# A change to a kernel

A Trainium2 kernel in raw Bass. Each change is traced through the code before it is run; then its result is given, and at the end why.

## The inputs

From the reference program:

~~~python
kernel_name = 'mk_decoder_preln_d1_seqx_r8_20c5a9'
~~~

The reference program's inputs, by name, type and shape:

~~~text
x: float32 [8, 128, 128]
ctx_1024: float32 [8, 128, 128]
L0_attn_Wq: float32 [128, 128]
L0_attn_Wk: float32 [128, 128]
L0_attn_Wv: float32 [128, 128]
L0_attn_Wo: float32 [128, 128]
L0_attn_log_c: float32 []
L0_attn_log_beta: float32 []
L0_xattn_igate_kernel: float32 [384, 4]
L0_xattn_igate_bias: float32 [4]
L0_xattn_fgate_kernel: float32 [384, 4]
L0_xattn_fgate_bias: float32 [4]
L0_xattn_outnorm_scale: float32 [128]
L0_ffn_router_w: float32 [8, 128]
L0_ffn_gate_w: float32 [8, 128, 256]
L0_ffn_gate_b: float32 [8, 256]
L0_ffn_up_w: float32 [8, 128, 256]
L0_ffn_up_b: float32 [8, 256]
L0_ffn_down_w: float32 [8, 256, 128]
L0_ffn_down_b: float32 [8, 128]
~~~

## The kernel

This version passes the check below. Parts that the changes do not touch are left out, as marked.

~~~python
import numpy as np
import concourse.bass as bass
from concourse import mybir
from contextlib import ExitStack
B, S, D = 8, 128, 128
NT = B * S
H, DH = 16, 8
XH, XD = 4, 32
E, F, FC = 8, 256, 2
CB = 4
NCH = B // CB
CT = CB * S
PB = 2
NP = B // PB
PT_ = PB * S
ACT_AT = {(13, 1): [("front", 0, 0)], (14, 2): [("front", 0, 2)], (22, 1): [("back", 0, 8)], (22, 2): [("outs", 7)],
          (28, 1): [("back", 1, 6)], (29, 2): [("back", 1, 7)], (32, 1): [("back", 1, 8)]}
DVE_AT = {(9, 5): [("stat", 0)], (10, 4): [("stat", 1)], (12, 4): [("stat", 2)], (13, 3): [("stat", 3)],
          (13, 7): [("front", 0, 1)],
          (22, 1): [("back", 0, 9)], (23, 1): [("late", 0), ("late", 1)], (24, 0): [("late", 2)],
          (24, 1): [("late", 3), ("late", 4), ("late", 5)], (25, 0): [("late", 6)],
          (25, 1): [("late", 7), ("late", 8)], (26, 1): [("late", 9), ("late", 10)], (27, 0): [("late", 11)],
          (27, 1): [("late", 12), ("late", 13), ("back", 1, 5)], (28, 1): [("back", 1, 6)],
          (29, 1): [("back", 1, 7)], (30, 1): [("back", 1, 8)], (36, 2): [("back", 1, 9)]}
PE_AT = {(13, 5): [("front", 0, 1), ("of_context", 0)], (14, 6): [("of_rows", 0)],
         (22, 1): [("back", 0, 8), ("outs", 7), ("back", 0, 9)], (28, 1): [("back", 1, 5)],
# ... lines 27 to 33 stand in the diff
M0 = NU + 6
WS = 3
LOWS = 2 * NCH
UW = 640
ST = S // 4
# ... lines 39 to 50 left out
B_ID = 0
# ... lines 52 to 57 left out
B_TOT = B_NSEL + CB
# ... lines 59 to 67 left out
def constants():
    c = np.zeros((128, C_TOT), np.float32)
    p = np.arange(128)
    d = p // 4 % DH
# ... lines 72 to 93 left out
    for part in range(3):
        b[8 * part:8 * part + 8, B_SEL:B_SEL + 8] = np.eye(8)
        for q, block in enumerate(BLOCKS[2:]):
            at = B_SEL2 + q * S
            for strip, j, w in block:
                b[8 * part + 2 * strip + j, at:at + w] = 1.0
# ... lines 100 to 109 left out
def head_rows():
    p = np.arange(128)
    return (8 * (p // 32 % 2) + 2 * (p % 4) + p // 64) * DH + p // 4 % DH
def stack_rows():
    return np.ones((3, 4 * PB, S), np.float32).astype(mybir.dt.np(mybir.dt.bfloat16))
def decoder_layer(nc, x, ctx, ctx_t, wq_t, wk_t, wv_t, wo_t, log_c, log_beta, gates_k, gates_b,
# ... lines 116 to 121 left out
    with es:
        def sb(name, shape, dt=fp32):
            return es.enter_context(nc.sbuf_tensor(name, shape, dt))
# ... lines 125 to 130 left out
        def sem(name):
            return es.enter_context(nc.semaphore(name))
        q_dram = nc.dram_tensor("q_split", [NP, 4, SLOTS, DH, 4, PT_], bf16, kind="Internal").ap()
        k_dram = nc.dram_tensor("k_split", [NP, SLOTS, 2, 2, DH, 4, PT_], bf16, kind="Internal").ap()
        n_dram = nc.dram_tensor("n_split", [NP, 2, 2, DH, 4, PT_], bf16, kind="Internal").ap()
        cf = sb("cf", [128, C_TOT])
        cb = sb("cb", [128, B_TOT], bf16)
        ident = cf[:, C_ID:C_ID + 128]
        ident_b = cb[:, B_ID:B_ID + 128]
        headblk = cf[:, C_BLK:C_BLK + 128]
        col = lambda k, p=slice(0, 128): cf[p, C_COL + k:C_COL + k + 1]
        x_sb = sb("x_sb", [128, B, D])
# ... lines 143 to 150 left out
        ctx_sb = sb("ctx_sb", [128, B, D])
        acc = ctx_sb
        ctx1 = sb("ctx1", [128, B, XH, XD + 1])
# ... lines 154 to 182 left out
        nsl = sb("nsl", [128, NCH, CT], bf16)
        vab = sb("vab", [128, B, 2, 4, 72])
        sk_, sn_ = ([sb(f"{n}{k}", [128, 4 * PB, 2, S], bf16) for k in range(2)] for n in ("stk", "stn"))
        sq_ = [sb(f"stq{k}", [128, 4, PT_], bf16) for k in range(2)]
# ... lines 187 to 203 left out
        o_sb = sb("o_sb", [128, H, DH + 1])
        o_rec = sb("o_rec", [128, H])
        o_n = sb("o_n", [128, PB, H, DH])
# ... lines 207 to 228 left out
        wts = sb("wts", [128, B, E])
# ... lines 230 to 236 left out
        hT = over(dist_mem, [128, 4, CT], at=4 * NT)
        yw = over(dist_mem, [128, CB, D], at=NT)
        P1 = es.enter_context(nc.psum_tensor("P1", [128, 2, 512], fp32))
        P2 = es.enter_context(nc.psum_tensor("P2", [128, 2, 512], fp32))
        P3 = es.enter_context(nc.psum_tensor("P3", [128, 2, 512], fp32))
# ... lines 242 to 248 stand in the diff
                 "x1_done gt_done causal_done nmT_full t_full pv_done oT_full wo_full g_full pre_done l1p_done "
                 "lf_done cs_full aT_done ar_full rm_done rx_done rt_full em_done enm_done ex_full dT_done cT_done hs_done hr_done lg_full "
                 "lg_done re_done rexp_done wts_done wT_full wT_done bias_full acc_done xhl_done w_ready "
                 "whi_done gu_full sil_done h_done y_full y_done added qk_full par_ln o_rec_done nm0_done nm1_done "
                 "qk2_full hh_full hvar_done xhi_done wg_done xblk_zero passed blk_done "
                 "zeroed zeroed_n v_spread").split()
        sm = {n: sem(n) for n in names}
        x_in = [sem(f"x_in{c}") for c in range(NCH)]
        stored = [sem(f"stored{p}") for p in range(NP)]
        stack_in = [sem(f"stack_in{k}") for k in range(2)]
        P1f, P2f, P3f = (P[:, :, :].rearrange("p a n -> p (a n)")[:, 0:UW] for P in (P1, P2, P3))
        block = es.enter_context(nc.Block())
        class At:
# ... lines 262 to 267 left out
            def there(self):
                return self.i is not None or 0 <= self.k < NU
            def n(self, more=0):
                v = self.k + more
                if self.i is None:
# ... lines 273 to 275 left out
            def batch(self, more=0):
                v = 2 * (self.k // 4) + (self.k % 2) + more
                if self.i is None:
# ... lines 279 to 283 left out
        def wait(eng, name, n):
            if n is None or (isinstance(n, int) and n <= 0):
                return
            eng.wait_ge(sm[name], n)
# ... lines 288 to 301 left out
        MV = ("mv0_done", "mv1_done", "mv2_done")
        def chunk(t, c):
            return t[:, c * CB:(c + 1) * CB]
        def tok(t, c, b=None):
            return t[:, c * CT:(c + 1) * CT] if b is None else t[:, c * CT + b * S:c * CT + (b + 1) * S]
        def wide(t, *shape):
            return t.broadcast_to(list(shape))
        def load_stack(sp, bp, k, first=False):
# ... lines 310 to 315 stand in the diff
                sp.dma_start(sq_[k][half[j], :, :].rearrange("p g t -> p (g t)"), q).then_inc(stack_in[k], 16)
            if first:
                sp.wait_ge(sm["k0_stored"], 16)
            for j in range(2):
# ... lines 320 to 326 stand in the diff
                sp.dma_start(sn_[k][last, :, j, :], norms).then_inc(stack_in[k], 16)
        def joint_bank(t):
            return PO[:, 384:512] if t.k == NU - 1 else PM[:, 0:128]
        def top_bank(t):
            return P2[0:24, 1, 0:64] if t.k in (NU - 3, NU - 2, NU - 1) and t.i is None else PM[0:24, 0:64]
        def front_banks(c):
            return (P1[:, 0, :], P1[:, 1, :]) if c == 0 else (P3[:, 0, :], P3[:, 1, :])
        def rows_bank(c):
            return PM[:, :] if c == 0 else P3[:, 0, :]
        def exp_bank(m):
            return P1[:, m % 2, :] if m < CB else P3[:, 0, :]
# ... lines 338 to 344 stand in the diff
            return (PO[:, :], PO[:, :]) if c == 0 else (P3[:, 0, :], P3[:, 1, :])
        def y_bank(z, b):
            if z < 2 * E - 1:
                return PO[:, b * D:(b + 1) * D]
            return (PM[:, 0:D], P3[:, 0, 0:D], P3[:, 1, 0:D], PO[:, 0:D])[b]
        @block.sync
        def _(sp):
# ... lines 352 to 359 left out
            sp.dma_start(cb[:, :], const_b).then_inc(sm["cb_in"], 16)
            sp.dma_start(chunk(x_sb, 1), xv[:, CB:B, :]).then_inc(x_in[1], 16)
# ... lines 362 to 371 left out
            for k in range(2):
                for j in range(2):
                    ones = slice(j * HALF + 6 * DH + 3, j * HALF + 6 * DH + 6)
                    sp.dma_start(sn_[k][ones, :, j, :], stack_init).then_inc(sm["stack0"], 16)
            sp.wait_ge(sm["stack0"], 64)
            def store_q(n, done):
                sp.wait_ge(sm["qsplit_done"], n // 2 + 1)
                sp.wait_ge(sm["low_done"], n // 2 * 2 + 2)
                cols = slice(n % 2 * PT_, (n % 2 + 1) * PT_)
                for jk in range(4):
# ... lines 382 to 399 stand in the diff
            store_q(1, stored[1])
            store_kn(1, stored[1], stored[1])
            sp.wait_ge(stored[1], 96)
            next_stack(1, 0)
            store_q(2, stored[2])
            store_kn(2, stored[2], stored[2])
            next_stack(1, 1)
            store_q(3, stored[3])
            store_kn(3, stored[3], stored[3])
# ... lines 409 to 431 left out
        def _(pool):
            link = linker(pool, "chain_p")
            pool.memset(eps_col[:, :], LN_EPS).then_inc(sm["init_done"], 1)
            for k in range(2):
                pool.memset(sn_[k][:, :, :, :].rearrange("p g j t -> p (g j t)").bitcast(fp32), 0.0).then_inc(sm["zeroed_n"], 1)
            link(pool.memset(vab[:, :, :, :, :], 0.0))
            for k in range(2):
                v4 = [vab[:, :, k, n, :].rearrange("p b (h n) -> p b h n", n=DH + 1) for n in range(4)]
                link(pool.memset(v4[0][:, :, :, DH], 1.0))
                link(pool.memset(v4[1][0:96, :, :, DH], 1.0))
                link(pool.memset(v4[2][96:128, :, :, DH], 1.0))
                link(pool.memset(v4[3][0:HALF, :, 0:8:2, DH], 1.0))
                link(pool.memset(v4[3][HALF:128, :, 1:8:2, DH], 1.0))
# ... lines 445 to 448 left out
            for c in range(NCH):
                pool.tensor_copy(split[c][:, 0, 7, :], cb[:, B_SLOT:B_SLOT + 1].to_broadcast([128, CT]))
                pool.tensor_copy(split[c][:, 1, 6, :], cb[:, B_SLOT + 1:B_SLOT + 2].to_broadcast([128, CT]))
# ... lines 452 to 478 left out
            def blocks(c):
                pool.wait_ge(sm["xblk_zero"], 16 * (c + 1))
                pool.wait_ge(sm["xT_done"], NO[1, c] + 1)
                for h in range(XH):
                    r = slice(h * XD, (h + 1) * XD)
# ... lines 484 to 490 left out
            def spread(c):
                pool.wait_ge(sm["v_done"], c + 1)
                rows = slice(c * CB, (c + 1) * CB)
                for k in range(2):
                    v4 = [vab[:, rows, k, n, :].rearrange("p b (h n) -> p b h n", n=DH + 1) for n in range(4)]
                    pool.tensor_copy(v4[1][0:96, :, :, 0:DH], v4[0][0:96, :, :, 0:DH])
                    last = pool.tensor_copy(v4[3][0:HALF, :, 0:8:2, 0:DH], v4[0][0:HALF, :, 0:8:2, 0:DH])
# ... lines 498 to 530 left out
        def _(act):
# ... lines 532 to 544 left out
            def norm_rstd(k, c):
                n = NO[k, c]
                wait(act, "xn_done", CB * (n - 1))
                rstd_start(CB * (c + 1), mv[:, n % 2, :, 1], eps_col[:, :], "r0_done", MV[k],
                           (rs[:, n % 2, 0, :], rs[:, n % 2, 1, :]))
            def evacuate_xT(n, src, dst):
                act.wait_ge(sm["tr_full"], n + 1)
                A(dst, src, ACT.Copy).then_inc(sm["xT_done"], 1)
# ... lines 553 to 557 left out
            for c in range(NCH):
                wait(act, "split_b", 2 * c)
                wait(act, "nrm_full", 2 * c)
                for s in range(2):
# ... lines 562 to 565 left out
                    A(qkf[:, s, :], P1[:, s, :], ACT.Copy, scale=sign).then_inc(sm["qkf_done"], 1)
# ... lines 567 to 571 left out
                for s in range(2):
                    act.wait_ge(sm["nrm_full"], 2 * c + s + 1)
                    bias = {} if s == 0 else {"bias": col(K_C)}
                    A(u0[:, s, :], P2[:, s, :], ACT.Identity, scale=coef[:, :], **bias)
                    A(wn[:, s, :], P2[:, s, :], ACT.Identity, scale=coef[:, :], **bias).then_inc(sm["wn_done"], 1)
                act.wait_ge(sm["v_full"], c + 1)
# ... lines 578 to 587 left out
            def at(s, place):
                stages = dict(front=front, outs=outs, back=back)
# ... lines 590 to 598 left out
            def outputs(x):
                act.wait_ge(sm["oT_full"], x.batch(1))
                wait(act, "wo_full", x.batch())
                A(oT[:, :], joint_bank(x), ACT.Copy).then_inc(sm["oT_done"], 1)
# ... lines 603 to 614 left out
            def step(s):
# ... lines 616 to 631 left out
                if x.ends_batch():
                    outputs(x)
# ... lines 634 to 654 left out
            def front(c, k):
                n = NO[1, c]
                f = [gf[:, c, i, :].rearrange("p (b h) -> p b h", b=CB) for i in range(2)]
                if k == 0:
                    norm_rstd(1, c)
                if k == 2:
                    act.wait_ge(sm["tr_full"], n + 1)
                    A(tok(xT, c), rows_bank(c), ACT.Copy).then_inc(sm["xT_done"], 1)
                if k == 3:
                    act.wait_ge(sm["pre_done"], c + 1)
                    link(A(f[0], gpre[:, c, :, XH:], ACT.Abs))
                    link(A(f[0], f[0], ACT.Exp, scale=-1.0))
                    A(f[0], f[0], ACT.Ln, bias=1.0).then_inc(sm["l1p_done"], 1)
                if k == 4:
                    act.wait_ge(sm["em_done"], c + 1)
                    A(enm[:, c, :], gf[:, c, 3, :], ACT.Exp, scale=-1.0).then_inc(sm["enm_done"], 1)
            def rows(m):
                act.wait_ge(sm["ex_full"], m + 1)
                wait(act, "cT_done", m - 1)
                for h in range(XH):
                    at_ = m % CB * XH + h
                    last = A(dT[:, m % 2, h, :], exp_bank(m)[:, h * S:(h + 1) * S], ACT.Exp,
                             bias=aT[:, m // CB, at_:at_ + 1])
                last.then_inc(sm["dT_done"], 1)
            def outs(m):
                act.wait_ge(sm["hh_full"], m + 1)
                if m == CB:
                    act.wait_ge(sm["hvar_done"], 1)
                    act.wait_ge(sm["hn_done"], 1)
                heads = cross_bank(m)[:, 0:132].rearrange("p (h n) -> p h n", h=XH)
                A(hs[:, m % CB, :, :], heads, ACT.Copy)
                A(hq[:, m % CB * XH:(m % CB + 1) * XH, :], heads[:, :, 0:XD], ACT.Square).then_inc(sm["hs_done"], 1)
            def back(c, k):
                n = NO[2, c]
                if c == 0 and k < 2:
                    some = slice(HG[0][k][0] * XH, HG[0][k][1] * XH)
                    rstd_start(k + 1, hst[:, 2, some], col(K_HEPS), "hr_done", "hvar_done", (hst[:, 3, some], hst[:, 4, some]))
                if k == 2:
                    norm_rstd(2, c)
                if k == 6:
                    evacuate_xT(n, back_banks(c)[0], tok(x3T, c))
                    act.wait_ge(sm["xT_done"], n + 1)
                    A(tok(xhi, c), tok(x3T, c), ACT.Copy).then_inc(sm["xhi_done"], 1)
                if k == 7:
                    act.wait_ge(sm["re_done"], c + 1)
                    e = rt[:, 2, :, :] if c == 0 else PM[:, 228:388].rearrange("p (k b e) -> p k b e", b=CB, e=E)[:, 2, :, :]
                    A(e, rt[:, 1, :, :], ACT.Exp).then_inc(sm["rexp_done"], 1)
                if k == 8:
                    act.wait_ge(sm["wT_full"], c + 1)
                    wait(act, "bias_full", c)
                    A(wtsT[:, :], router_banks(c)[0][0:E, :], ACT.Copy).then_inc(sm["wT_done"], 1)
            def silu(z):
                for f in range(FC):
# ... lines 708 to 710 left out
                    A(sil[:, f, :], (P1, P2)[f][:, 0, :], ACT.Silu, bias=gub[:, 0, one:one + 1]).then_inc(sm["sil_done"], 1)
            def scaled(z):
# ... lines 713 to 715 left out
                for b in range(CB):
                    last = A(yw[:, b, :], PO[:, b * D:(b + 1) * D], ACT.Copy, scale=wts[:, b, z:z + 1])
                last.then_inc(sm["y_done"], 1)
            def tail():
                u = {k: At(None, k) for k in range(NU)}
                exponent(u[12])
                outputs(u[10])
# ... lines 723 to 725 left out
                front(0, 3)
                exponent(u[13])
                tops_taken(u[14])
                outputs(u[11])
                exponent(u[14])
                tops_taken(u[15])
                exponent(u[15])
# ... lines 733 to 747 stand in the diff
                back(0, 0)
# ... lines 749 to 759 stand in the diff
            tail()
            for z in range(2 * E):
                silu(z)
                at(M0 + z, 1)
                if 1 <= z <= E:
# ... lines 765 to 767 left out
        def _(dve):
# ... lines 769 to 792 left out
            def root_step(t, half, r, to=None):
                link(V.tensor_tensor(t, half, r, ALU.mult))
                link(V.tensor_tensor(t, t, r, ALU.mult))
                link(V.scalar_tensor_tensor(r if to is None else to, t, 1.5, r, ALU.add, ALU.mult))
# ... lines 797 to 803 left out
            def norm_rows(n, src, c):
                p = n % 2
                if n != NO[2, 1]:
                    dve.wait_ge(sm["r0_done"], n + 1)
                    refine(mv[:, p, :, 1], LN_EPS, rs[:, p, 1, :], rs[:, p, 2, :], rs[:, p, 4, :])
                wait(dve, "tr_full", n)
                for b in range(CB):
                    V.tensor_scalar(xn[:, b, :], src[:, c * CB + b, :], mv[:, p, b, 0:1], rs[:, p, 4, b:b + 1],
                                    ALU.subtract, ALU.mult).then_inc(sm["xn_done"], 1)
# ... lines 813 to 821 left out
            for c in range(NCH):
                for s in range(2):
# ... lines 824 to 826 left out
                    dve.wait_ge(sm["qkf_done"], 2 * c + s + 1)
# ... lines 828 to 842 left out
                V.tensor_scalar(nsl[:, c, :], ksl[:, :], col(K_M36), None, ALU.mult).then_inc(sm["split_done"], 1)
            def at(s, place):
                stages = dict(front=front, back=back, stat=stat, late=late)
                for stage, *which in DVE_AT.get((s, place), ()):
                    stages[stage](*which)
            def taken(t):
# ... lines 849 to 852 left out
                o = PO[:, bl * 144:(bl + 1) * 144].rearrange("p (h n) -> p h n", n=DH + 1)
                V.tensor_copy(o_sb[:, :, :], o).then_inc(sm["o_copied"], 1)
            def inverted(t):
                dve.wait_ge(sm["o_copied"], t.batch(1))
                V.reciprocal(o_rec[:, :], o_sb[:, :, DH]).then_inc(sm["o_rec_done"], 1)
            def divided(t):
                dve.wait_ge(sm["o_rec_done"], t.batch(1))
                V.tensor_tensor(o_n[:, t.k % 2, :, :], o_sb[:, :, 0:DH],
                                o_rec[:, :].unsqueeze(2).broadcast_to([128, H, DH]), ALU.mult).then_inc(sm["o_done"], 1)
            def residual(t):
                dve.wait_ge(sm["wo_full"], t.batch(1))
                b = bass.ds(t.batch(1) - 1, 1)
                V.tensor_tensor(x1[:, b, :].rearrange("p a d -> p (a d)"), joint_bank(t),
                                x_sb[:, b, :].rearrange("p a d -> p (a d)"), ALU.add).then_inc(sm["x1_done"], 1)
# ... lines 867 to 890 left out
            def lowest(low, part):
                if part == 0:
                    wait(dve, "causal_done", low.n(1))
                    d = dist[:, low.k % 4, :]
                    wait(dve, "nmT_full", low.n(-1))
                    m = nm[:, low.k % 2, 0, :].rearrange("p (s j) -> p s j", j=2)
                    for strip in (3, 2, 1, 0):
                        last = V.tensor_reduce(m[:, strip, :], strip_of(d, strip), AX.X, ALU.min, negate=True)
                    last.then_inc(sm["nm0_done"], 1)
                if part == 1:
                    wait(dve, "nm0_done", low.n(1))
                    V.tensor_tensor(nm[:, low.k % 2, 1, :], nm[:, low.k % 2, 0, :], nm_top[:, low.k % 2, 0:8],
                                    ALU.subtract).then_inc(sm["nm1_done"], 1)
                if part == 2:
                    wait(dve, "nm1_done", low.n(1))
                    V.tensor_tensor(nm[:, low.k % 2, 2, :], nm[:, low.k % 2, 1, :], nm_top[:, low.k % 2, 8:16],
                                    ALU.subtract).then_inc(sm["nm_done"], 1)
# ... lines 908 to 946 left out
            def stat(b):
                p = NO[1, b // CB] % 2
                dve.wait_ge(sm["x1_done"], b + 1)
                link(V.bn_stats(bst[:, p, b % CB, :], x1[:, b, :]))
                V.bn_aggr(mv[:, p, b % CB, :], bst[:, p, b % CB, :]).then_inc(sm["mv1_done"], 1)
            def front(c, k):
# ... lines 953 to 978 left out
                if k == 6:
# ... lines 980 to 989 left out
                    V.tensor_tensor(rblk[:, :, :], tops[:, c, :].unsqueeze(1).broadcast_to(full),
                                    cb[0:80, B_HEAD:B_HEAD + XH].unsqueeze(2).broadcast_to(full), ALU.mult).then_inc(sm["rx_done"], 1)
# ... lines 992 to 994 left out
            def rows(m):
                dve.wait_ge(sm["qk2_full"], m + 1)
                dve.wait_ge(sm["dT_done"], m + 1)
                wait(dve, "hh_full", m - 1)
                V.scalar_tensor_tensor(cT[:, m % 2].rearrange("p h s -> p (h s)"), qk_bank(m), XD ** -0.5,
                                       dT[:, m % 2].rearrange("p h s -> p (h s)"), ALU.mult,
                                       ALU.mult).then_inc(sm["cT_done"], 1)
# ... lines 1002 to 1012 left out
            def denominator(c, g):
# ... lines 1014 to 1016 left out
                dve.wait_ge(sm["hs_done"], CB * c + b1)
# ... lines 1018 to 1028 left out
            def gained(c, g):
                den, st, gain = scratch(c)
                b0, b1, some, _ = group(c, g)
                dve.wait_ge(sm["hs_done"], CB * c + b1)
                V.tensor_tensor(gain[:, some, :].rearrange("p (b h) n -> p b h n", h=XH), hs[:, b0:b1, :, 0:XD],
                                scale_row[:, :].rearrange("p (h n) -> p h n", h=XH).unsqueeze(1).broadcast_to([128, b1 - b0, XH, XD]),
                                ALU.mult).then_inc(sm["hn_done"], 1)
# ... lines 1036 to 1043 left out
            def normed(c, g):
                den, st, gain = scratch(c)
                b0, b1, some, count = group(c, g)
                dve.wait_ge(sm["hn_done"], count)
                link(V.tensor_tensor(gain[:, some, :], gain[:, some, :],
                                     hst[:, 7, some].unsqueeze(2).broadcast_to([128, (b1 - b0) * XH, XD]), ALU.mult))
            def joined(c, g):
                den, st, gain = scratch(c)
                b0, b1, some, _ = group(c, g)
                t = slice(c * CB + b0, c * CB + b1)
                link(V.tensor_tensor(x2[:, t, :], x1[:, t, :], gain[:, some, :].rearrange("p (b h) n -> p b (h n)", h=XH), ALU.add))
# ... lines 1055 to 1062 left out
            def head(c, g, k):
                if k == 0:
                    denominator(c, g)
                if k == 1:
                    variance(c, g)
                if k == 2:
                    gained(c, g)
                if k == 3:
                    head_root(c, g)
                    over_denominator(c, g)
                if k == 4:
                    normed(c, g)
                if k == 5:
                    joined(c, g)
                if k == 6:
                    second_stats(c, g)
            def late(k):
# ... lines 1080 to 1094 left out
                if k == 8:
                    joined(1, 0)
                if k == 9:
                    second_stats(1, 0)
                if k == 10:
                    dve.wait_ge(sm["mv2_done"], 2 * CB)
# ... lines 1101 to 1103 left out
            def back(c, k):
                n = NO[2, c]
                route = [(late_rt if c == 1 and q % 2 == 0 else rt)[:, q, :, :] for q in range(5)]
                if k == 5:
                    norm_rows(n, x2, c)
                if k == 6:
                    dve.wait_ge(sm["xhi_done"], c + 1)
                    V.tensor_tensor(tok(xlo, c), tok(x3T, c), tok(xhi, c), ALU.subtract).then_inc(sm["xhl_done"], 1)
                if k == 7:
                    dve.wait_ge(sm["lg_full"], c + 1)
                    V.tensor_copy(lg[:, :, :], back_banks(c)[1][:, 0:CB * E].rearrange("p (b e) -> p b e", b=CB)).then_inc(sm["lg_done"], 1)
                    dve.wait_ge(sm["lg_done"], c + 1)
                    for b in range(CB):
                        last = V.max(top[:, b, :], lg[:, b, :])
                    link(last)
                    for b in range(CB):
                        V.max_index(topi[:, b, :], top[:, b, :], lg[:, b, :])
                    all_ = [128, CB, E]
                    link(V.tensor_tensor(route[1][:, :, :], lg[:, :, :], top[:, :, 0:1].broadcast_to(all_), ALU.subtract))
                    V.tensor_copy(route[0][:, :, 0:2], topi[:, :, 0:2]).then_inc(sm["re_done"], 1)
                if k == 8:
                    dve.wait_ge(sm["re_done"], c + 1)
                    all_ = [128, CB, E]
                    iota = cf[:, C_IOTA:C_IOTA + CB * E].rearrange("p (b e) -> p b e", b=CB)
                    V.tensor_tensor(route[3][:, :, :], iota, route[0][:, :, 0:1].broadcast_to(all_), ALU.is_equal)
                    link(V.tensor_tensor(route[4][:, :, :], iota, route[0][:, :, 1:2].broadcast_to(all_), ALU.is_equal))
                    link(V.tensor_tensor(route[3][:, :, :], route[3][:, :, :], route[4][:, :, :], ALU.add))
                    dve.wait_ge(sm["rexp_done"], c + 1)
                    link(V.tensor_tensor(route[4][:, :, :], route[2][:, :, :], route[3][:, :, :], ALU.mult))
                    V.tensor_reduce(rsum[:, 0, :], route[2][:, :, :], AX.X, ALU.add)
                    link(V.tensor_reduce(rsum[:, 1, :], route[4][:, :, :], AX.X, ALU.add))
                    link(V.scalar_tensor_tensor(rsum[:, 2, :], rsum[:, 0, :], 1e-9, rsum[:, 1, :], ALU.mult, ALU.add))
                    link(V.reciprocal(rsum[:, 3, :], rsum[:, 2, :]))
                    V.tensor_tensor(chunk(wts, c), route[4][:, :, :], rsum[:, 3, :].unsqueeze(2).broadcast_to(all_), ALU.mult).then_inc(sm["wts_done"], 1)
                if k == 9:
                    dve.wait_ge(sm["bias_full"], c + 1)
                    if c == 1:
                        dve.wait_ge(sm["y_done"], WAIT_BIAS + 1)
                    V.tensor_tensor(chunk(acc, c), chunk(x2 if c == 0 else acc, c), router_banks(c)[1].rearrange("p (b d) -> p b d", b=CB),
                                    ALU.add).then_inc(sm["acc_done"], 1)
            def hidden(z):
                for f in range(FC):
# ... lines 1146 to 1148 left out
                    V.scalar_tensor_tensor(hT[:, z % 2 * 2 + f, :], (P1, P2)[f][:, 1, :], gub[:, 1, one:one + 1],
# ... lines 1150 to 1170 left out
            def tail():
# ... lines 1172 to 1176 left out
                lowest(u[13], 0)
                product(u[15])
                divided(u[11])
                lowest(u[13], 1)
                lowest(u[13], 2)
                far_selection(u[14])
# ... lines 1183 to 1217 stand in the diff
                front(1, 7)
                head(0, 0, 1)
# ... lines 1220 to 1233 stand in the diff
            tail()
            for z in range(2 * E):
                hidden(z)
                at(M0 + z, 1)
                if z > E:
                    weigh(z - 1)
                at(M0 + z, 2)
            weigh(2 * E - 1)
        @block.tensor
        def _(pe):
# ... lines 1244 to 1251 stand in the diff
            pe.wait_ge(sm["wqkv_in"], 48)
            others = wv_sb[:, :].rearrange("p (m q n) -> p m q n", m=8, q=2)[:, :, 1, :]
            for c in range(NCH):
                if c == 0:
                    transpose_rows(NO[0, 0], PM)
                pe.wait_ge(sm["xT_done"], NO[0, c] + 1)
                for s, w in enumerate((wq_sb, wk_sb)):
                    wait(pe, "sq_done", 2 * c)
                    mm(P1[:, s, :], w[:, :], tok(xT, c)).then_inc(sm["qk_full"], 1)
                if c == 0:
                    transpose_rows(NO[0, 1], PM)
                wait(pe, "v_done", c)
                for b in range(CB):
                    mm(P3[:, 0, b * S:(b + 1) * S], tok(xT, c, b), wv_sb[:, :])
                for b in range(CB):
                    mm(P3[HALF:128, 1, b * 64:(b + 1) * 64], tok(xT, c, b)[:, 0:HALF], others)
                wait(pe, "wn_done", 2 * c)
                for s in range(2):
                    pe.wait_ge(sm["sq_done"], 2 * c + s + 1)
                    mm(P2[:, s, :], headblk, qk_sq[:, s, :]).then_inc(sm["nrm_full"], 1)
                for b in range(CB):
                    last = mm(PO[96:128, b * S:(b + 1) * S], tok(xT, c, b)[:, 0:ST], wv_sb[:, :])
                last.then_inc(sm["v_full"], 1)
            def scores(u, P, right, done):
                k, bl = u.k % 4 // 2, u.k % 2
                for strip in (3, 2, 1, 0):
                    for g in range(4):
                        q = sq_[k][:, g, bl * S + strip * ST:bl * S + (strip + 1) * ST]
                        keys = right[k][:, g * PB + bl, :, 0:(strip + 1) * ST]
                        last = mm(strip_of(P[g * ST:(g + 1) * ST, :], strip), q, keys)
                last.then_inc(sm[done], 1)
            def pair_count(u, each):
                m = (u.k // 4 + 1) * each
                return m if u.i is None else u.i * each + m
            def at(s, place):
                stages = dict(front=front, of_context=of_context, of_rows=of_rows, outs=outs, back=back)
                for stage, *which in PE_AT.get((s, place), ()):
                    stages[stage](*which)
            def projected(t):
                pe.wait_ge(sm["oT_done"], t.batch(1))
                mm(joint_bank(t), oT[:, :], wo_sb[:, :]).then_inc(sm["wo_full"], 1)
            def values(t):
                wait(pe, "pT_done", t.n(1))
                k, bl = t.k % 4 // 2, t.k % 2
                b = t.k // 4 * PB + bl
                wait(pe, "v_spread", b // CB + 1)
                if t.k % 4 in (0, 3):
                    wait(pe, "o_copied", t.batch())
                out_ = PO[:, bl * 144:(bl + 1) * 144]
                for g in range(4):
                    for n in (0, 2, 4, 1, 3):
                        w = pT[:, t.k % 2, n * S + g * ST:n * S + (g + 1) * ST]
                        first = 2 * (4 * k + g)
                        if n == 4:
                            last = mm(out_[ST:2 * ST, first * 9:first * 9 + 18], w, vab[:, b, k, 3, g * 18:(g + 1) * 18])
                            continue
                        for strip, j, _ in BLOCKS[n]:
                            of = {3: 0, 2: 1, 0: 2}[strip]
                            at_ = (first + j) * 9
                            last = mm(out_[strip * ST:(strip + 1) * ST, at_:at_ + 9], w,
                                      vab[:, b, k, of, (2 * g + j) * 9:(2 * g + j + 1) * 9])
                last.then_inc(sm["pv_done"], 1)
            def maxima(t):
                wait(pe, "nm_done", t.n(1))
                wait(pe, "shift_done", t.n())
                if t.k == NU - 4:
                    pe.wait_ge(sm["xT_done"], NO[1, 0] + 1)
                if t.k >= NU - 3:
                    pe.wait_ge(sm["sel_done"], NU)
                else:
                    x_ = t - 3
                    if x_.ends_batch():
                        wait(pe, "x1_done", x_.batch(1))
                mm(top_bank(t).bitcast(bf16), nm_top[:, t.k % 2, :], ident_b,
                   is_transpose=True).then_inc(sm["nmT_full"], 1)
            def turned(t):
                wait(pe, "shift_done", t.n(1))
                wait(pe, "pT_done", t.n())
                for n, block in enumerate(BLOCKS):
                    to = P3f[:, n * S:(n + 1) * S]
                    mm(to, dist[:, t.k % 4, n * S:(n + 1) * S], ident, stop=False, is_transpose=True)
                    strip, j, _ = block[0]
                    c1, c2 = B_SEL + 2 * strip + j, B_SEL2 + (n - 2) * S
                    pick = cb[:, c1:c1 + 1].to_broadcast([128, S]) if len(block) == 1 else cb[:, c2:c2 + S]
                    last = mm(to, pick, shift[:, :], start=False)
                last.then_inc(sm["t_full"], 1)
            def joined(t):
                pe.wait_ge(sm["o_done"], t.batch(1))
                u2 = t + 2
                if u2.there():
                    wait(pe, "shift_done", u2.n(1))
                if t.k % 4 == 3 and t.k < NU - 1:
                    pe.wait_ge(sm["x1_done"], t.batch())
                mm(joint_bank(t), o_n[:, t.k % 2, :, :].rearrange("p h n -> p (h n)"), ident, is_transpose=True).then_inc(sm["oT_full"], 1)
            def step(s):
                k_ = s.k
                u = s + 1
                if u.there():
# ... lines 1350 to 1352 left out
                    pe.wait_ge(stack_in[k], pair_count(u, 96))
                    pass_waits(pe)
                    scores(u, P2f, sn_, "n1_full")
                u = s + 2
                if u.there():
                    wait(pe, "e2_done", u.n())
                    k = u.k % 4 // 2
                    pe.wait_ge(stack_in[k], pair_count(u, 96))
# ... lines 1361 to 1363 left out
                if t.ends_batch():
                    projected(t)
                t = s - 3
                if t.there():
                    values(t)
# ... lines 1369 to 1374 left out
                if t.ends_batch():
                    joined(t)
# ... lines 1377 to 1381 left out
            def of_context(c):
# ... lines 1383 to 1385 left out
                for b in range(CB):
                    last = mm(G[:, b * 3 * XH:(b + 1) * 3 * XH], tok(ctxT, c, b), wg[:, :])
                last.then_inc(sm["gc_full"], 1)
            def of_rows(c):
                G = front_banks(c)[1]
                pe.wait_ge(sm["xT_done"], NO[1, c] + 1)
                if c == 1:
                    pe.wait_ge(sm["vmean_done"], c + 1)
                for b in range(CB):
                    last = mm(G[:, 96 + b * 2 * XH:96 + (b + 1) * 2 * XH], tok(xT, c, b), wg_raw[:, 0, :])
# ... lines 1396 to 1402 stand in the diff
                    transpose_rows(NO[1, c], rows_bank(c))
                if k == 3:
                    pe.wait_ge(sm["lf_done"], c + 1)
                    mm(G[:, 48:64], tri[:, :], gf[:, c, 2, :]).then_inc(sm["cs_full"], 1)
                if k == 4:
                    pe.wait_ge(sm["aT_done"], c + 1)
                    mm(Z[0:CB * XH, 0:S], aT[:, c, :], ident, is_transpose=True).then_inc(sm["ar_full"], 1)
                if k == 5:
                    pe.wait_ge(sm["rm_done"], c + 1)
                    mm(G[:, 64:80], runmax[0:CB * XH, c, :], ident[0:CB * XH, 0:CB * XH], is_transpose=True).then_inc(sm["rt_full"], 1)
            def ex(m):
# ... lines 1414 to 1422 left out
                ahead = cb[:, B_MASK:B_MASK + S].unsqueeze(1).broadcast_to([128, XH, S])
                mm(exp_bank(m).rearrange("p (h s) -> p h s", h=XH), ident_b, ahead, stop=False)
                pick = cb[0:80, B_NSEL + b:B_NSEL + b + 1].to_broadcast([80, S])
                last = mm(exp_bank(m), pick, rblk[:, :, :].rearrange("p h s -> p (h s)"), start=False)
                last.then_inc(sm["ex_full"], 1)
            def qk(m):
                c, b = m // CB, m % CB
                if b == 0:
                    pe.wait_ge(sm["blk_done"], c + 1)
                    if c == 0:
                        pe.wait_ge(sm["sel_done"], NU)
                    else:
                        pe.wait_ge(sm["x1_done"], B)
                wait(pe, "cT_done", m)
                mm(qk_bank(m), tok(ctxT, c, b), xblk[c][:, b].rearrange("p h s -> p (h s)")).then_inc(sm["qk2_full"], 1)
            def outs(m):
                if m % CB == 0:
                    pe.wait_ge(sm["centred"], m // CB + 1)
# ... lines 1441 to 1447 stand in the diff
            def back(c, k):
                T, U = back_banks(c)
                W, V = router_banks(c)
                if k == 5:
                    pe.wait_ge(sm["dT_done"], CB * (c + 1))
                    transpose_rows(NO[2, c], T)
                if k == 6:
                    pe.wait_ge(sm["xT_done"], NO[2, c] + 1)
                    for b in range(CB):
                        last = mm(U[:, b * E:(b + 1) * E], tok(x3T, c, b), rw[:, :])
                    last.then_inc(sm["lg_full"], 1)
                if k == 8:
                    pe.wait_ge(sm["wts_done"], c + 1)
                    if c == 0:
                        pe.wait_ge(sm["x1_done"], B)
                    for b in range(CB):
                        last = mm(W[0:E, b * S:(b + 1) * S], wts[:, c * CB + b, :], ident, is_transpose=True)
                    last.then_inc(sm["wT_full"], 1)
                if k == 9:
                    pe.wait_ge(sm["lg_done"], c + 1)
                    pe.wait_ge(sm["wT_done"], c + 1)
                    for b in range(CB):
                        last = mm(V[:, b * D:(b + 1) * D], wtsT[:, b * S:(b + 1) * S], db[:, :])
                    last.then_inc(sm["bias_full"], 1)
            def gate_up(z):
                c = z // E
                pe.wait_ge(sm["w_ready"], z + 1)
                if z == 0:
                    pe.wait_ge(sm["exp_in"], 48)
                    pe.wait_ge(sm["lg_done"], 1)
                    pe.wait_ge(sm["xT_done"], NO[2, 0] + 1)
                    pe.wait_ge(sm["hs_done"], CB)
                if z == c * E:
                    pe.wait_ge(sm["xhl_done"], c + 1)
                for f in range(FC):
                    wait(pe, "h_done", z * 2 + f - 1)
                    P = (P1, P2)[f]
                    for g in range(2):
                        cols = slice(f * 128, (f + 1) * 128)
                        mm(P[:, g, :], whi[z % WS][:, g, cols], tok(xhi, c), stop=False)
                        mm(P[:, g, :], whi[z % WS][:, g, cols], tok(xlo, c), start=False, stop=False)
                        last = mm(P[:, g, :], wlo[z % WS][:, g, cols], tok(xhi, c), start=False)
                    last.then_inc(sm["gu_full"], 1)
            def down(z):
# ... lines 1492 to 1498 left out
                for b in range(CB):
                    if z == 2 * E - 1 and b == CB - 1:
                        pe.wait_ge(sm["y_done"], z)
                    for f in range(FC):
                        last = mm(y_bank(z, b), hT[:, z % 2 * 2 + f, b * S:(b + 1) * S], wd[:, z % E * FC + f, :],
# ... lines 1504 to 1508 left out
            def tail():
                u = {k: At(None, k) for k in range(NU)}
                projected(u[10])
                values(u[12])
                maxima(u[13])
                turned(u[13])
                joined(u[11])
                maxima(u[14])
                front(0, 3)
# ... lines 1518 to 1566 stand in the diff
                gate_up(z)
                at(M0 + z, 1)
                if z > 0:
                    down(z - 1)
                at(M0 + z, 2)
            down(2 * E - 1)
def kernel(**inputs):
# ... lines 1574 to 1598 left out
    out = nc.dram_tensor("out", (B, S, D), mybir.dt.float32, kind="ExternalOutput").ap()
# ... lines 1600 to 1602 left out
~~~

## The check

Each version is built for the chip and then run in the instruction-level simulator with its race detector on. The run must end, and the outputs must be finite and agree with the reference within bounds. A version can fail by a data race, a semaphore race, a deadlock, NaN or inf, wrong values, a read of memory that it has not written, or a refusal by the build. The simulator fills memory that was never written with NaN and refuses most reads of bytes that still belong to an earlier tile.

## Change 1, to the kernel above

~~~diff
--- before.py
+++ after.py
@@ -27,7 +27,7 @@
          (29, 1): [("back", 1, 6)], (32, 1): [("back", 1, 8)], (36, 2): [("back", 1, 9)]}
 POOL_BLOCKS = 1
 WAIT_BIAS = 13
-WARM = (4, 3)
+WARM = (3, 5)
 LAST_STEP = 14
 HALF = S // 2
 NU = 2 * B
@@ -242,7 +242,7 @@
         PO = es.enter_context(nc.psum_tensor("PO", [128, 512], fp32))
         PM = es.enter_context(nc.psum_tensor("PM", [128, 512], fp32))
         names = ("cf_in par_in cb_in wqkv_in misc_in ctx_in exp_in stack0 out_done qsplit_done "
-                 "q0_stored k0_stored n0_stored hn_done mv0_done mv1_done mv2_done r0_done xn_done tr_full xT_done v_full nrm_full qkf_done "
+                 "q0_stored k0_stored hn_done mv0_done mv1_done mv2_done r0_done xn_done tr_full xT_done v_full nrm_full qkf_done "
                  "sq_done v_done wn_done split_b split_c split_done low_done centred vmean_done gc_full coef_done init_done chain_a "
                  "chain_d chain_p d2_full n1_full e2_done l1_done sqn_done wt_done lp_done ds_done pT_done "
                  "shift_done oT_done ge_done da_done sel_done prod_done dist_done nm_done o_copied o_done "
@@ -310,6 +310,10 @@
             n = bass.ds(bp, 1)
             half = [slice(j * HALF, (j + 1) * HALF) for j in range(2)]
             if first:
+                for j in range(2):
+                    rows = slice((2 * j + k) * 32, (2 * j + k + 1) * 32)
+                    last = slice(j * HALF + HALF - DH, (j + 1) * HALF)
+                    sp.dma_start(sn_[k][last, :, j, :], nsl[rows, 0, 0:PT_].rearrange("p (b t) -> p b t", t=S)).then_inc(stack_in[k], 16)
                 sp.wait_ge(sm["q0_stored"], 64)
             for j in range(2):
                 q = q_dram[n, 2 * j + k].rearrange("a s d g t -> (a s d) (g t)")
@@ -320,7 +324,7 @@
                 keys = k_dram[n, :, j, k].rearrange("a s d g (b t) -> (a s) d (g b) t", t=S)
                 sp.dma_start(sk_[k][half[j], :, j, :], keys).then_inc(stack_in[k], 16)
             if first:
-                sp.wait_ge(sm["n0_stored"], 16)
+                return
             for j in range(2):
                 last = slice(j * HALF + HALF - DH, (j + 1) * HALF)
                 norms = n_dram[n, j, k].rearrange("a d g (b t) -> (a d) (g b) t", t=S)
@@ -338,7 +342,7 @@
         def qk_bank(m):
             return P2[:, 0, :] if m < CB else PM[:, :]
         def cross_bank(m):
-            return P2[:, 1, :] if m < CB else P3[:, 1, :]
+            return (P2[:, 1, :], PM[:, :])[m % 2] if m < CB else P3[:, 1, :]
         def back_banks(c):
             return (P1[:, 0, :], P1[:, 1, :]) if c == 0 else (P3[:, 0, :], P3[:, 1, :])
         def router_banks(c):
@@ -382,18 +386,20 @@
                     rows = slice(jk * 32, (jk + 1) * 32)
                     sp.dma_start(q_dram[n, jk].rearrange("s d g t -> (d g) s t"),
                                  split[n // 2][rows, 0, :, cols]).then_inc(done, 16)
-            def store_kn(n, k_done, n_done):
+            def store_kn(n, k_done, n_done=None):
                 sp.wait_ge(sm["split_done"], n // 2 + 1)
                 cols = slice(n % 2 * PT_, (n % 2 + 1) * PT_)
                 sp.dma_start(k_dram[n].rearrange("s j k d g t -> (j k d g) s t"),
                              split[n // 2][:, 1, :, cols]).then_inc(k_done, 16)
+                if n_done is None:
+                    return
                 sp.dma_start(n_dram[n].rearrange("j k d g t -> (j k d g) t"), nsl[:, n // 2, cols]).then_inc(n_done, 16)
             def next_stack(bp, k):
                 sp.wait_ge(sm["d2_full"], bp * 4 + (2 * k - 2))
                 sp.wait_ge(sm["n1_full"], bp * 4 + (2 * k - 2))
                 load_stack(sp, bp, k)
             store_q(0, sm["q0_stored"])
-            store_kn(0, sm["k0_stored"], sm["n0_stored"])
+            store_kn(0, sm["k0_stored"])
             sp.wait_ge(sm["zeroed"], 1)
             for k in range(2):
                 load_stack(sp, 0, k, first=True)
@@ -733,15 +739,15 @@
                 rows(0)
                 front(0, 4)
                 outputs(u[14])
+                outputs(u[15])
                 rows(1)
-                outputs(u[15])
                 front(1, 0)
                 outs(0)
                 rows(2)
+                outs(1)
                 front(1, 2)
+                front(1, 3)
                 rows(3)
-                outs(1)
-                front(1, 3)
                 outs(2)
                 outs(3)
                 rows(4)
@@ -749,11 +755,11 @@
                 front(1, 4)
                 rows(5)
                 outs(4)
+                back(0, 2)
                 rows(6)
                 outs(5)
-                back(0, 2)
+                back(0, 6)
                 rows(7)
-                back(0, 6)
                 outs(6)
                 back(0, 7)
             steps(step, -1, LAST_STEP)
@@ -1183,35 +1189,37 @@
                 far_selection(u[15])
                 residual(u[10])
                 front(0, 3)
-                for part in range(3):
-                    lowest(u[14], part)
+                lowest(u[14], 0)
+                lowest(u[14], 1)
+                lowest(u[14], 2)
                 front(0, 4)
-                for part in range(3):
-                    lowest(u[15], part)
+                lowest(u[15], 0)
+                lowest(u[15], 1)
+                lowest(u[15], 2)
                 front(0, 5)
+                front(0, 6)
                 residual(u[11])
-                front(0, 6)
                 stat(4)
                 stat(5)
                 front(0, 7)
                 taken(u[14])
                 inverted(u[14])
                 divided(u[14])
-                rows(0)
                 taken(u[15])
                 inverted(u[15])
                 divided(u[15])
+                rows(0)
                 residual(u[14])
                 stat(6)
-                rows(1)
                 residual(u[15])
                 stat(7)
+                rows(1)
                 front(1, 1)
                 rows(2)
                 front(1, 2)
                 front(1, 3)
+                front(1, 4)
                 rows(3)
-                front(1, 4)
                 front(1, 5)
                 front(1, 6)
                 head(0, 0, 0)
@@ -1220,14 +1228,14 @@
                 head(0, 0, 2)
                 rows(4)
                 head(0, 0, 3)
-                rows(5)
                 head(0, 0, 4)
                 head(0, 0, 5)
+                head(0, 0, 6)
+                rows(5)
+                back(0, 5)
                 rows(6)
-                head(0, 0, 6)
-                back(0, 5)
+                back(0, 6)
                 rows(7)
-                back(0, 6)
                 back(0, 7)
                 back(0, 8)
             steps(step, -1, LAST_STEP)
@@ -1244,8 +1252,8 @@
             def mm(out_, lhsT, rhs, start=True, stop=True, **more):
                 return nc.tensor.matmul(out_, lhsT, rhs, start=start, stop=stop, **more)
             def transpose_rows(n, P):
-                pe.wait_ge(sm["xn_done"], CB * (n + 1))
                 for b in range(CB):
+                    pe.wait_ge(sm["xn_done"], CB * n + b + 1)
                     last = mm(P[:, b * S:(b + 1) * S], xn[:, b, :], ident, is_transpose=True)
                 last.then_inc(sm["tr_full"], 1)
             pe.wait_ge(sm["cf_in"], 16)
@@ -1396,7 +1404,7 @@
                 last.then_inc(sm["g_full"], 1)
             def stay_warm(n):
                 for _ in range(n):
-                    mm(PM[:, :], ident_b, cb[:, 0:512])
+                    mm(PO[:, :], ident_b, cb[:, 0:512])
             def front(c, k):
                 Z, G = front_banks(c)
                 if k == 1:
@@ -1441,7 +1449,7 @@
                 if m == CB:
                     pe.wait_ge(sm["em_done"], 2)
                 pe.wait_ge(sm["cT_done"], m + 1)
-                wait(pe, "hs_done", m)
+                wait(pe, "hs_done", m - 1 if 0 < m < CB else m)
                 for h in range(XH):
                     last = mm(cross_bank(m)[:, h * 33:(h + 1) * 33], cT[:, m % 2, h, :], ctx1[:, m, h, :])
                 last.then_inc(sm["hh_full"], 1)
@@ -1518,49 +1526,49 @@
                 turned(u[14])
                 maxima(u[15])
                 front(0, 4)
-                projected(u[11])
                 values(u[13])
                 turned(u[15])
+                projected(u[11])
                 front(0, 5)
                 values(u[14])
                 ex(0)
+                values(u[15])
                 qk(0)
-                values(u[15])
+                joined(u[14])
+                joined(u[15])
+                projected(u[14])
                 ex(1)
-                joined(u[14])
-                projected(u[14])
-                joined(u[15])
-                qk(1)
                 projected(u[15])
                 of_context(1)
+                qk(1)
                 outs(0)
                 ex(2)
                 qk(2)
+                outs(1)
                 front(1, 1)
                 ex(3)
                 of_rows(1)
-                outs(1)
                 qk(3)
                 front(1, 3)
+                front(1, 4)
                 outs(2)
-                front(1, 4)
+                front(1, 5)
                 outs(3)
-                stay_warm(WARM[0])
-                front(1, 5)
-                stay_warm(WARM[1])
                 ex(4)
                 qk(4)
                 ex(5)
+                outs(4)
+                stay_warm(WARM[0])
                 qk(5)
-                outs(4)
                 ex(6)
+                outs(5)
+                stay_warm(WARM[1])
                 qk(6)
-                outs(5)
+                back(0, 5)
                 ex(7)
-                qk(7)
-                back(0, 5)
                 outs(6)
                 back(0, 6)
+                qk(7)
             steps(step, -2, LAST_STEP)
             tail()
             for z in range(2 * E):
~~~

### Trace

1. The hunks, in order.
- `WARM = (3, 5)`: warm-up matmul counts.
- Names: `n0_stored` is dropped.
- `load_stack`: with `first`, two DMAs go from `nsl` straight to `sn_[k]`, adding to `stack_in[k]`; it returns before the norm loads.
- `cross_bank`: odd m < CB moves from `P2[:, 1, :]` to `PM[:, :]`.
- `store_kn`: the norm store is optional; the first call omits it.
- ACT tail: `outputs(u[15])`, `outs(1)`, `front(1, 3)`, `back(0, 2)`, `back(0, 6)` move earlier.
- DVE tail: `rows`, `front`, `head`, `back` are reordered.
- `transpose_rows`: one `xn_done` wait per b.
- `stay_warm`: writes PO, not PM.
- PE `outs`: the `hs_done` wait is m - 1 for 0 < m < CB.
- PE tail: reordered; both `stay_warm` calls move later.

2. Names and first stack load. Every printed use of `n0_stored` is removed. `store_kn(0, ...)` on the same queue waits `split_done` >= 1. That count comes from the DVE write of `nsl[:, 0, :]`, so the source is written. Targets are partitions 56..63 of each half; the ones rows are 51..53, so they are disjoint. `stack0` >= 64 is waited before. The zeroing wait for `sn_` lies in omitted lines.

3. Are values and counts kept? The old store put row (j k d g) of `nsl` in `n_dram`. The new slice starts at row (2j + k) * 32, giving (d g), b, t. The target [8, 8, 128] is d, (g b), t. Both are 8192 elements in one flat order. The two sides split their dims differently; the Trainium skill describes DMAs whose sides are split differently, so nothing printed refuses it. Increments per k are 2 + 2 + 2 DMAs of 16 = 96, which equals `pair_count(u, 96)` for the first pair. `n_dram[0]` is not stored now, and the printed later call starts at bp = 1. This closes.

4. `transpose_rows`: for n = 0 the waits are 1, 2, 3, 4. `norm_rows` increments once per b in order, so each `xn[:, b, :]` is ready; the last count equals the old one.

5. PE and DVE, u[14] and u[15]. `values(u[15])` has 15 % 4 == 3 and waits `o_copied` >= 7, so `taken(u[14])` is finished with PO. `joined(u[14])` needs `o_done` 7; DVE gives it after `stat(5)`, which waited `x1_done` 6, so `residual(u[11])` is finished with PM. `joined(u[15])` waits `o_done` 8, so `taken(u[15])` is finished before PO[:, 384:512] is written. `projected(u[14])` waits `oT_done` 7. `outputs(u[15])` waits `wo_full` 7. No cycle appears: PE joined14, joined15, proj14, proj15 meets ACT out14, out15 and DVE div14, div15, resid14, resid15.

6. `projected(u[11])` after `turned(u[15])`: `turned` needs `shift_done` 16 and `pT_done` 15. ACT reaches these after `outputs(u[11])`, which needs only `joined(u[11])` and `projected(u[10])`. The DVE now runs `lowest(u[15], ...)` and `front(0, 6)` before `residual(u[11])`, and the printed lines of those need no `wo_full` 6. No cycle.

7. `stay_warm` in PO: do earlier PO readers finish? `qk(4)` comes first on PE and waits `x1_done` >= 8, so `residual(u[15])` has read PO. `projected(u[15])` waited `oT_done` 8. The matmuls are in PE order before any later PO use. This closes.

8. `outs(1)` in PM: last earlier readers are `outputs(u[14])` and `residual(u[14])`. The first is covered by `oT_done` 7. For the second, `outs(1)` waits `cT_done` >= 2. DVE `rows(1)` now follows `stat(7)`, which waits `x1_done` 8. This closes. The wait `hs_done` 0 is skipped, rightly, since P2 bank 1 is not touched.

9. `outs(2)`: P2 bank 1, `hs_done` >= 1, so `outs(0)` on ACT has read it. `outs(3)`: PM, `hs_done` >= 2, so `outs(1)` on ACT has read it. The two-bank rotation is sound among the outs themselves.

10. Who writes PM after `outs(3)`? `qk_bank(m)` is `PM[:, :]` for m >= CB. PE order is `outs(3)`, `ex(4)`, `qk(4)`. ACT's `outs(3)` reads PM twice: the Copy into `hs` and the Square into `hq`, with `hs_done` going to 4 on the second. Does `qk(4)` wait for `hs_done` 4?
Its lines: `blk_done` 2, `x1_done` 8, and `wait(pe, "cT_done", m)` = 4. `blk_done` comes from Pool, whose printed waits are `xblk_zero` and `xT_done`. `x1_done` 8 predates `outs(1)`. `cT_done` 4 is DVE `rows(3)`, which needs `qk2_full` 4, `dT_done` 4 and `hh_full` 2. None follows ACT's `outs(3)`.

11. Could `ex(4)` supply the order? Its first lines are left out. It reads `rblk` (DVE `front(1, 6)`, `rx_done` 2) and writes `P3[:, 0, :]`. ACT's queue after the change reads front(1, 3), `rows(3)`, `outs(2)`, `outs(3)`, `rows(4)`. A `dT_done` wait can be at most 4 there, since `rows(4)` itself needs `ex_full` 5; that is ACT's `rows(3)`, before `outs(3)`. The DVE runs `front(1, 6)` before `head(0, 0, 0)`, whose `denominator` is where the printed `hs_done` wait sits. ACT's `front(1, 4)` also comes after `rows(4)`. So no visible path carries `hs_done` 4 to PE before `qk(4)`; the first printed PE wait on it is `outs(4)`, after `qk(4)`. Only a wait hidden in `ex` that carries `hs_done` 4, directly or through another engine, would help, and `ex` had no need of one while `cross_bank` was P2.

12. Consequence: `qk(4)` writes all 512 columns of PM while ACT may still be reading columns 0:132. The Trainium skill says a TensorE write and a ScalarE read in one bank and quadrant collide with an error and wrong data. Before the change, `outs(3)` used P2 bank 1, not PM.

13. The rest: `outs(4)` uses P3 bank 1 with `hs_done` 4 and `em_done` 2. `back(0, 5)` waits `dT_done` 4 for P1. DVE `rows(5)`, `rows(6)`, `rows(7)` still follow the PE order of `qk`. No deadlock found.

14. Ranking: the single fault is the unordered PM pair, `qk(4)` write against ACT `outs(3)` read. A race detector that works by ordering meets it on any schedule. The forecast is a data race; the doubt is the omitted head of `ex`.

Verdict before the run: it fails with a data race (chance of passing: 17 in 100).

### Result

The version failed with a data race.

~~~text
PsumBankConflict: PSUM bank conflict (core 0): Activation READ(PM) and the earlier PE WRITE(PM) both use PSUM bank 7, partitions 0-31, and nothing orders them: the earlier instruction is PE instruction #1253 and engine Activation is only synchronized with PE instructions through #1250.
Prior Instruction I-4003 :  PE Matmult wait:S[cT_done]>=4 out=[dt.float32@PM_set:[[512, 128], [1, 512]]] in=[dt.float32@dist_set:[[2560, 128], [1, 512]], dt.float32@split_mem_set+2560:[[8192, 128], [1, 128]]] start_tensor_calc=True stop_tensor_calc=True tile_size=(128, 128) tile_position=(0, 0)  update:S[qk2_full]++1
Current Instruction I-1076 : ACT Activation wait:S[hh_full]>=4 out=[dt.float32@split_mem_set+3468:[[8192, 128], [1, 132]]] in=[dt.float32@PM_set:[[512, 128], [1, 132]], 0, 1, 0] func=ActivationFunctionType.Copy 
~~~

## Trying a fix

Steps 10 to 12 found it. PE #1253, with `cT_done` >= 4 and `qk2_full`, is `qk(4)`. ACT's Copy waiting `hh_full` >= 4 is `outs(3)`, ordered only through PE #1250. The repair must make `qk(4)` wait `hs_done` 4, keeping the rotation of `cross_bank`.

~~~diff
--- before.py
+++ after.py
@@ -1442,4 +1442,5 @@
                     else:
                         pe.wait_ge(sm["x1_done"], B)
+                        pe.wait_ge(sm["hs_done"], CB)
                 wait(pe, "cT_done", m)
                 mm(qk_bank(m), tok(ctxT, c, b), xblk[c][:, b].rearrange("p h s -> p (h s)")).then_inc(sm["qk2_full"], 1)
~~~

The fourth `hs_done` comes from ACT's Square in `outs(3)`, after its Copy, so both reads of PM end before `qk(4)` writes. ACT reaches it with only `hh_full` 4 and earlier work needed, all issued before `qk(4)` on PE, so no cycle appears. Later `qk` calls follow in PE order. The remaining risk is a second conflict hidden behind this one, perhaps in the moved `stay_warm` or in left-out lines. Chance of passing: 85 in 100.

The patched version passed the check.

The pass confirms in the simulator that `qk(4)` now follows the `hs_done` 4 of `outs(3)`; the patched version was not run on a chip. The patch cures the fault and keeps the two-bank rotation. It holds `qk(4)`, and the PE instructions queued behind it, until that read has ended. The `x1_done` wait beside it is implied by `cT_done` 4. The other hunks passed together, and none was tested alone.

## Why change 1 failed

The deciding rule stands in the Trainium skill's page "PSUM — Partial Sum Buffer" and in the message: two engines' accesses to one bank and quadrant must be ordered.

In the earlier kernel `outs(3)` stood in `P2[:, 1, :]`, so `x1_done` was enough for `PM`. On a chip, overlap raises the collision error and corrupts the read; not run there.

The trace in hindsight. The forecast was right, and by the true cause. Steps 10 and 11 decided it, and they hold. Step 11 rested on the left-out head of `ex`, guessing that it holds no `hs_done` wait; the message settles that doubt, since it reports the write of `qk(4)` as the earlier access, which a wait for `hs_done` 4 before it would rule out. Steps 2 and 6 also touch omitted lines, the zeroing wait and the bodies behind `shift_done` and `pT_done`; the patched version's pass, which keeps those lines, supports them in the simulator. Step 3's support for the differing dims was thin, and the same pass settles it there.

To carry over. When a change moves a product into a PSUM bank that a later matmul on PE reuses, check that this matmul is ordered, by its own wait or by a chain of waits, after the last access by another engine to the same bank and quadrant under the new layout; a wait that covered the bank's former readers need not cover the new one.
